# Differential attention, layer norm, expert-choice routing and a mixture-of-experts FFN

A Trainium2 kernel in raw Bass, and a series of changes to it. Each change is traced through the code, then its result is given.

Each compute engine runs the same `slot(h, i, ...)` schedule over `H` heads, with fixed lags between the stages of a query tile, and semaphore counts carry the order between engines. The printed schedule fits B = 2 and `TPH` = 16: two layer norms are written out, and the slots of `AT_LN`, 18 to 22, must lie in `range(TPH, TPH + LAG_Y)` with N a multiple of 512. The tensor engine forms most products as three matmuls on high and low parts; its products and transposes go into the PSUM buffers `ring`, `t_ps`, `u_ps` and `o_ps`; the scalar engine, the vector engine and Pool split, normalise and add the results into `xres`. The tail slots already normalise batch 0; after them come the transposes of `x1`, the gate matmuls into `o_ps`, a softmax over experts and a threshold search of `LEVELS` = 10 rounds. The chosen tokens then go through the expert FFN, and the weighted results are added into `acc_t`.

## The inputs

The reference program's inputs, by name, type and shape:

~~~text
L0_attn_X: float32 [2, 1024, 128]
L0_attn_Wq: float32 [2048, 128]
L0_attn_Wk: float32 [2048, 128]
L0_attn_Wv: float32 [2048, 128]
L0_attn_Wo: float32 [128, 2048]
L0_attn_lambda_q1: float32 [8, 128]
L0_attn_lambda_k1: float32 [8, 128]
L0_attn_lambda_q2: float32 [8, 128]
L0_attn_lambda_k2: float32 [8, 128]
L0_attn_rms_scale: float32 [256]
L0_ffn_gate_w: float32 [128, 8]
L0_ffn_w1: float32 [8, 128, 512]
L0_ffn_w2: float32 [8, 512, 128]
~~~

## The kernel

This version passes the check below. Parts that the changes do not touch are left out, as marked.

~~~python
import concourse.bass as bass
from concourse import mybir
from contextlib import ExitStack
import math
F32 = mybir.dt.float32
F32R = mybir.dt.float32r
I32 = mybir.dt.int32
ALU = mybir.AluOpType
ACT = mybir.ActivationFunctionType
AX = mybir.AxisListType
def need(eng, sem, value):
    if isinstance(value, int) and value <= 0:
        return
    eng.wait_ge(sem, value)
def build(nc, X, Wq, Wk, Wv, Wo, lq1, lk1, lq2, lk2, rms_scale, gate_w, w1, w2, out):
    B, N, D = X.shape
    H, DH = lq1.shape
    DV = 2 * DH
    E = gate_w.shape[1]
    F = w1.shape[2]
    P = 128
    QT = N // P
    KT = N // P
    TPH = B * QT
    GT = 4
    GPH = TPH // GT
    NC = 512
    NCH = N // NC
    PER = KT // GT
    CAP = int(2.0 * N / E)
    LAMBDA_INIT = 0.8 - 0.6 * math.exp(-0.3)
    SCALE = 1.0 / math.sqrt(DH)
    EPS = 1e-5
    WWN = DV + D
    FT = F // P
    FD = FT // 2
    CT = CAP // P
    SL = B * CAP
    assert CAP % P == 0 and SL == NC
    R = B * E
    REP = P // R
    LB = REP.bit_length() - 1
    LEVELS = 30 // LB
    LAG_T = 1
    LAG_U = 6
    LAG_O = 10
    LAG_Y = 11
    AT_QB, AT_WT, AT_WP, AT_M, AT_QA = (1, 2), 4, 6, 9, (11, 13)
    AT_LN = (18, 19, 20, 21, 22)
    AT_WW = 10
    ctx = ExitStack()
    with ctx:
        def sb(name, shape, dt=F32):
            return ctx.enter_context(nc.sbuf_tensor(name, shape, dt))
        def ps(name, shape, dt=F32):
            return ctx.enter_context(nc.psum_tensor(name, shape, dt))
        def sem(name):
            return ctx.enter_context(nc.semaphore(name))
# ... lines 59 to 152 left out
        w_dram = nc.dram_tensor("w_dram", (R, N), F32).ap()
        slot_dram = nc.dram_tensor("slot_dram", (R, N), F32).ap()
# ... lines 155 to 161 left out
        const_ready = sem("const_ready")
        xt_ready, xt_hi_done, xt_split = sem("xt_ready"), sem("xt_hi_done"), sem("xt_split")
        xk_hi_done, xk_split = sem("xk_hi_done"), sem("xk_split")
        lam_prod, lam_sum, lam_exp, lam_diag, lam_ps = (
            sem("lam_prod"), sem("lam_sum"), sem("lam_exp"), sem("lam_diag"), sem("lam_ps"))
        lam_ready, lam_head, rms_ready = sem("lam_ready"), sem("lam_head"), sem("rms_ready")
        m_ready, m_hi_done, m_split = sem("m_ready"), sem("m_hi_done"), sem("m_split")
        q_ready, q_hi_done, q_split = sem("q_ready"), sem("q_hi_done"), sem("q_split")
        wt_ready, wt_hi_done, wt_split = sem("wt_ready"), sem("wt_hi_done"), sem("wt_split")
        wp_ready, wp_hi_done, wp_split, ww_installed = (
            sem("wp_ready"), sem("wp_hi_done"), sem("wp_split"), sem("ww_installed"))
        scores_ready, negmax_ready, prob_ready = sem("scores_ready"), sem("negmax_ready"), sem("prob_ready")
        rs2_ready, coef_ready, attn_ready = sem("rs2_ready"), sem("coef_ready"), sem("attn_ready")
        t_ready, t_copied, at_hi_done, at_split = sem("t_ready"), sem("t_copied"), sem("at_hi_done"), sem("at_split")
        u_ready, u_hi_done, u_split = sem("u_ready"), sem("u_hi_done"), sem("u_split")
        s1sq_ready = sem("s1sq_ready")
        o_ready, ssq_ready, es1_ready, var_ready, fac_ready, y_added = (
            sem("o_ready"), sem("ssq_ready"), sem("es1_ready"), sem("var_ready"), sem("fac_ready"), sem("y_added"))
        out_done = sem("out_done")
        eps_ready, ln_sum, ln_mean, ln_cent, ln_sq, ln_ssq, ln_var, ln_fac, ln_done = (
            sem("eps_ready"), sem("ln_sum"), sem("ln_mean"), sem("ln_cent"), sem("ln_sq"), sem("ln_ssq"),
            sem("ln_var"), sem("ln_fac"), sem("ln_done"))
        gate_in, x1t_ready, x1t_copied, x1_hi_done, x1_split = (
            sem("gate_in"), sem("x1t_ready"), sem("x1t_copied"), sem("x1_hi_done"), sem("x1_split"))
        gate_ready, gate_step, gate_exp, rows_ready, rows_copied = (
            sem("gate_ready"), sem("gate_step"), sem("gate_exp"),
            sem("rows_ready"), sem("rows_copied"))
        topk_const, base_ready, cand_ready, cnt_ready, hit_ready, votes_ready, step_ready = (
            sem("topk_const"), sem("base_ready"), sem("cand_ready"), sem("cnt_ready"), sem("hit_ready"),
            sem("votes_ready"), sem("step_ready"))
        next_ready, tie_step, w_stored, slots_stored = (
# ... lines 193 to 206 left out
        def q_index(h, which, m):
            return 4 * h + (2 if which == "b" else 0) + m
        def o_bank(r, last):
            if not last or r < TPH - LAG_O:
                return o_ps[:, :]
            return ring[r % 4 // 2][:, (r % 2) * NC:(r % 2 + 1) * NC]
        def exists(h, r, first):
            return not (first and r < 0)
        block = ctx.enter_context(nc.Block())
        def heads(eng, slot):
            for i in range(TPH):
                slot(0, i, True, False, False)
            with eng.Fori(1, H - 1) as h:
                for i in range(TPH):
                    slot(h, i, False, False, False)
            for i in range(TPH):
                slot(H - 1, i, False, True, False)
            for i in range(TPH, TPH + LAG_Y):
                slot(H - 1, i, False, True, True)
        def experts(eng, step_of):
            step_of(0, True, False)
            step_of(1, False, False)
            with eng.Fori(2, E - 2) as e:
                step_of(e, False, False)
            step_of(E - 2, False, False)
            step_of(E - 1, False, False)
            step_of(E, False, True)
        def is_at(e, n):
            return isinstance(e, int) and e == n
        @block.sync
        def _(sp):
# ... lines 238 to 244 left out
            def load_qk(h):
                sp.dma_start(wq_s[:, :, :], wq_v[bass.ds(h, 1)].rearrange("a e m d -> (a e) m d")).then_inc(qk_in, 16)
                sp.dma_start(wk_s[:, :, :], wk_v[bass.ds(h, 1)].rearrange("a e m d -> (a e) m d")).then_inc(qk_in, 16)
            def load_vo(h):
                sp.dma_start(wv_s[:, :, :], wv_v[bass.ds(h, 1)].rearrange("a e m d -> (a e) m d")).then_inc(vo_in, 16)
                sp.dma_start(wo_s[:, :], wo_v[bass.ds(h, 1)].rearrange("a d e -> (a d) e")).then_inc(vo_in, 16)
# ... lines 251 to 263 left out
            def load_w1(e):
                sp.dma_start(w1_raw, w1[bass.ds(e, 1)].rearrange("a c f -> (a c) f")).then_inc(w1_in, 16)
            def load_w2(e):
                sp.dma_start(w2_raw.rearrange("p (f c) -> p f c", f=FT),
                             w2_v[bass.ds(e, 1)].rearrange("a p f c -> (a p) f c")).then_inc(w2_in, 16)
            def load_row(dst, rows_d, e, b, came):
                src = rows_d.rearrange("(b e) n -> b e n", b=B)[b][bass.ds(e, 1), :]
                sp.dma_start(dst[:, b * N:(b + 1) * N],
                             src.rearrange("a n -> (a n)").partition_broadcast(P)).then_inc(came[b], 16)
            sp.wait_ge(at_split, H * TPH)
            load_w1(0)
            load_w2(0)
            sp.wait_ge(rows_copied, 1)
            sp.dma_start(w_dram, rows[0:P:REP, :]).then_inc(w_stored, 16)
            sp.wait_ge(tie_step, 8)
            sp.dma_start(slot_dram, cum[0:P:REP, :]).then_inc(slots_stored, 16)
            sp.wait_ge(slots_stored, 16)
            sp.wait_ge(slot_tok_ready, 1)
# ... lines 282 to 286 left out
            def next_w1(e):
                sp.wait_ge(w1_split, e)
                load_w1(e)
            def next_w2(e):
                sp.wait_ge(w2_split, e)
                load_w2(e)
            def next_slots(e):
                for b in range(B):
                    sp.wait_ge(sca_ready, 2 * (e - 1) + b + 1)
                    load_row(slot_of, slot_dram, e, b, slots_in)
            def next_weights(e):
                for b in range(B):
                    sp.wait_ge(prod_ready, NCH * (B * (e - 1) + b + 1))
                    load_row(weights, w_dram, e, b, w_in)
# ... lines 301 to 318 left out
        def _(pool):
# ... lines 320 to 327 left out
            pool.wait_ge(eps_ready, 1)
            def ln_factors(n):
                c = slice((n % B) * QT, (n % B + 1) * QT)
                pool.wait_ge(ln_ssq, n + 1)
                pool.tensor_tensor(stat[:, 1, c], stat[:, 1, c], ln_eps[:, c], ALU.add).then_inc(ln_var, 1)
                pool.wait_ge(ln_var, n + 1)
                pool.tensor_tensor(stat[:, 2, c], stat[:, 1, c], neg_half[:, c], ALU.pow).then_inc(ln_fac, 1)
            for b in range(B):
                pool.wait_ge(xk_hi_done, b + 1)
                s = slice(b * QT, (b + 1) * QT)
                pool.tensor_tensor(xk_lo[:, s, :], xres[:, s, :], xk_hi[:, s, :].bitcast(F32),
                                   ALU.subtract).then_inc(xk_split, 1)
            def slot(h, i, first, last, tail):
                t = TPH * h + i
                r = i - LAG_T
                if exists(h, r, first) and r < TPH:
                    tt, par, g = t - LAG_T, r % 2, (r // GT) % 2
                    need(pool, t_copied, tt + 1)
                    gabs = GPH * h + r // GT
                    if not (first and r // GT < 2):
                        pool.wait_ge(u_ready, gabs - 1)
                    s1 = psum1[:, r % TPH:r % TPH + 1]
                    pool.tensor_tensor(s1sq[:, r % TPH:r % TPH + 1], s1, s1, ALU.mult).then_inc(s1sq_ready, 1)
                    c = slice((r % GT) * P, (r % GT + 1) * P)
                    src = at32[:, par, :].rearrange("p (k q) -> p k q", q=P)
                    pool.tensor_scalar(at_hi[:, g, :, c], src, 1.0, 0.0, ALU.mult, ALU.add).then_inc(at_hi_done, 1)
                r = i - LAG_O
                if exists(h, r, first) and r < TPH:
                    tt, par = t - LAG_O, r % 2
                    pool.wait_ge(s1sq_ready, tt + 1)
                    need(pool, var_ready, tt - 1)
                    pool.tensor_tensor(es1[:, par:par + 1], s1sq[:, r % TPH:r % TPH + 1], eps_c[:, 0:1],
                                       ALU.mult).then_inc(es1_ready, 1)
                    pool.wait_ge(es1_ready, tt + 1)
                    pool.wait_ge(ssq_ready, tt + 1)
                    pool.tensor_tensor(var_o[:, par:par + 1], ssq[:, par:par + 1], es1[:, par:par + 1],
                                       ALU.add).then_inc(var_ready, 1)
                    need(pool, y_added, tt - 1)
                    pool.wait_ge(var_ready, tt + 1)
                    pool.tensor_tensor(fac[:, par:par + 1], var_o[:, par:par + 1], neg_half[:, 0:1],
                                       ALU.pow).then_inc(fac_ready, 1)
                r = i - LAG_T
                if exists(h, r, first) and r < TPH:
                    tt = t - LAG_T
                    pool.wait_ge(at_hi_done, tt + 1)
                    pool.tensor_tensor(at_lo[:, g, :, c], src, at_hi[:, g, :, c].bitcast(F32),
                                       ALU.subtract).then_inc(at_split, 1)
                if tail and i == AT_LN[3]:
                    ln_factors(0)
            heads(pool, slot)
            pool.memset(grp[:, :], 1.0).then_inc(topk_const, 1)
            pool.memset(base[:, :], 0).then_inc(topk_const, 1)
            pool.memset(pw[:, :], float(2 ** (LB * (LEVELS - 1)))).then_inc(topk_const, 1)
            pool.iota(jcur[:, :], pattern=[[0, 1]], base=0, channel_multiplier=1).then_inc(topk_const, 1)
            by_group = grp[:, :].rearrange("p (g j) -> p g j", j=REP)
            pool.wait_ge(topk_const, 4)
            pool.affine_select(out=by_group, in_=by_group, compare_op=ALU.is_ge, fill=0.0, base=0,
                               pattern=[[-REP, R], [0, REP]], channel_multiplier=1).then_inc(topk_const, 1)
            pool.wait_ge(topk_const, 5)
            pool.affine_select(out=by_group, in_=by_group, compare_op=ALU.is_ge, fill=0.0, base=REP - 1,
                               pattern=[[REP, R], [0, REP]], channel_multiplier=-1).then_inc(topk_const, 1)
            pool.iota(slot_row_i[:, :], pattern=[[1, CAP]], base=1, channel_multiplier=0).then_inc(topk_const, 1)
            pool.iota(slot_col_i[:, :], pattern=[[P, CT]], base=1, channel_multiplier=1).then_inc(topk_const, 1)
            for n in range(1, B):
                ln_factors(n)
            for b in range(B):
                s = slice(b * QT, (b + 1) * QT)
                pool.wait_ge(x1_hi_done, b + 1)
                pool.tensor_tensor(x1_lo[:, s, :], x1[:, s, :], x1_hi[:, s, :].bitcast(F32),
                                   ALU.subtract).then_inc(x1_split, 1)
            def w_lower(raw, hi, lo, hi_done, split, e):
                pool.wait_ge(hi_done, e + 1)
                pool.tensor_tensor(lo, raw.rearrange("p (f c) -> p f c", c=P), hi.bitcast(F32),
                                  ALU.subtract).then_inc(split, 1)
            w_lower(w1_raw, w1_hi, w1_lo, w1_hi_done, w1_split, 0)
            w_lower(w2_raw, w2_hi, w2_lo, w2_hi_done, w2_split, 0)
            def add_out(e):
                for k in range(B * NCH):
                    n = B * NCH * e + k
                    pool.wait_ge(prod_ready, n + 1)
                    c = slice(k * NC, (k + 1) * NC)
                    pool.tensor_tensor(acc_t[:, c], acc_t[:, c], prod[:, k % 2, :], ALU.add).then_inc(acc_added, 1)
            def ffn(e, first, tail):
                if not tail:
                    for f in range(FD, FT):
                        pool.wait_ge(g_hi_done, FT * e + f + 1)
                        pool.tensor_tensor(g_lo[:, f, :], gelu[:, f, :], g_hi[:, f, :].bitcast(F32),
                                           ALU.subtract).then_inc(g_split_p, 1)
                    if not is_at(e, E - 1):
                        w_lower(w1_raw, w1_hi, w1_lo, w1_hi_done, w1_split, e + 1)
# ... lines 418 to 425 left out
        def _(act):
# ... lines 427 to 429 left out
            def q_round(h, which, maps=(0, 1)):
                for m in maps:
                    b = 1 if which == "b" else 0
                    for c in range(NCH):
                        cols = slice(c * NC, (c + 1) * NC)
                        act.wait_ge(q_ready, NCH * q_index(h, which, m) + c + 1)
                        act.activation(q_hi[:, b, m, cols], ring[m][:, cols], ACT.Copy).then_inc(q_hi_done, 1)
            def ln_squares(n):
                b = n % B
                act.wait_ge(ln_cent, n + 1)
                act.activation(sq[:, b * QT:(b + 1) * QT, :], x1[:, b * QT:(b + 1) * QT, :],
                               ACT.Square).then_inc(ln_sq, 1)
            q_round(0, "a")
            act.wait_ge(lam_sum, 2)
            act.activation(lam_s[:, 2:4], lam_s[:, 0:2], ACT.Exp).then_inc(lam_exp, 1)
            def slot(h, i, first, last, tail):
                t = TPH * h + i
                def q_rounds(m):
                    if not tail and i == AT_QB[m]:
                        q_round(h, "b", (m,))
                    if not last and i == AT_QA[m]:
                        q_round(h + 1, "a", (m,))
                r = i - LAG_O
                if r % GT == 0 and exists(h, r, first) and r < TPH:
                    g = GPH * h + r // GT
                    need(act, u_ready, g + 1)
                    need(act, o_ready, GT * g)
                    act.activation(u_hi[:, :], u_ps[:, :], ACT.Copy).then_inc(u_hi_done, 1)
                if not tail:
                    par = i % 2
                    for m in range(2):
                        need(act, negmax_ready, 2 * t + m + 1)
                        need(act, attn_ready, t - 1)
                        if m == 0:
                            need(act, s1sq_ready, t - TPH + 1)
                        sums = psum1[:, i:i + 1] if m == 0 else psum2[:, par:par + 1]
                        act.activation(prob[:, par, m, :], ring[m][:, :], ACT.Exp, bias=negmax[:, par, m:m + 1],
                                       accum_out=sums).then_inc(prob_ready, 1)
                q_rounds(0)
                r = i - LAG_T
                if exists(h, r, first) and r < TPH:
                    tt = t - LAG_T
                    act.wait_ge(t_ready, tt + 1)
                    need(act, at_split, tt - 1)
                    act.activation(at32[:, r % 2, :], t_ps[:, :], ACT.Copy).then_inc(t_copied, 1)
                q_rounds(1)
                r = i - LAG_O
                if exists(h, r, first) and r < TPH:
                    tt, par = t - LAG_O, r % 2
                    act.wait_ge(o_ready, tt + 1)
                    need(act, var_ready, tt - 1)
                    need(act, ssq_ready, tt - 1)
                    act.activation(osq[:, par, :], o_bank(r, last)[:, 0:DV], ACT.Square,
                                   accum_out=ssq[:, par:par + 1]).then_inc(ssq_ready, 1)
                if tail and i == AT_LN[1]:
                    ln_squares(0)
            heads(act, slot)
            for n in range(1, B):
                ln_squares(n)
            for b in range(B):
                act.wait_ge(x1t_ready, b + 1)
                act.activation(acc_t[:, b * N:(b + 1) * N], x1t_ps[b][:, :], ACT.Copy).then_inc(x1t_copied, 1)
            for b in range(B):
                s = slice(b * QT, (b + 1) * QT)
                act.activation(x1_hi[:, s, :], x1[:, s, :], ACT.Copy).then_inc(x1_hi_done, 1)
            act.wait_ge(gate_step, 2)
            act.activation(pr[:, :, :], pr[:, :, :], ACT.Exp).then_inc(gate_exp, 1)
            act.activation(gelu_first[:, :], eps_c[:, :], ACT.Gelu).then_inc(ticked, 1)
            def w_round(raw, hi, came, used, hi_done, e):
                act.wait_ge(came, 16 * (e + 1))
                if not is_at(e, 0):
                    act.wait_ge(*used)
                act.activation(hi, raw.rearrange("p (f c) -> p f c", c=P), ACT.Copy).then_inc(hi_done, 1)
            def xs_copy(e):
                for part, (dst, src) in enumerate(((xs_hi, u_ps), (xs_lo, o_ps))):
                    act.wait_ge(xs_ready, 2 * (e + 1))
                    if part == 0 and not is_at(e, 0):
                        act.wait_ge(up_ready, FT * e)
                    act.activation(dst[:, :], src[:, :], ACT.Copy).then_inc(xs_copied, 1)
            w_round(w1_raw, w1_hi, w1_in, None, w1_hi_done, 0)
            w_round(w2_raw, w2_hi, w2_in, None, w2_hi_done, 0)
            xs_copy(0)
            def ffn(e, first, tail):
                if tail:
                    return
# ... lines 515 to 543 left out
        def _(dve):
# ... lines 545 to 548 left out
            for b in range(B):
                c = slice(b * N, (b + 1) * N)
                dve.wait_ge(xt_hi_done, b + 1)
                dve.tensor_tensor(xt_lo[:, c], ring[b][:, :], xt_hi[:, c].bitcast(F32),
                                  ALU.subtract).then_inc(xt_split, 1)
            def m_parts(h):
                dve.wait_ge(m_ready, h + 1)
                src = ring[0][:, 0:2 * D].rearrange("p (m d) -> p m d", m=2)
                dve.tensor_scalar(m_hi[:, :, :], src, SCALE, None, ALU.mult).then_inc(m_hi_done, 1)
                dve.wait_ge(m_hi_done, h + 1)
                dve.scalar_tensor_tensor(out=m_lo[:, :, :], in0=src, scalar=SCALE, in1=m_hi[:, :, :].bitcast(F32),
                                         op0=ALU.mult, op1=ALU.subtract).then_inc(m_split, 1)
            def q_parts(h, which, maps=(0, 1)):
                for m in maps:
                    b = 1 if which == "b" else 0
                    for c in range(NCH):
                        cols = slice(c * NC, (c + 1) * NC)
                        dve.wait_ge(q_hi_done, NCH * q_index(h, which, m) + c + 1)
                        dve.tensor_tensor(q_lo[:, b, m, cols], ring[m][:, cols], q_hi[:, b, m, cols].bitcast(F32),
                                          ALU.subtract).then_inc(q_split, 1)
            def layer_norm(n):
                b = n % B
                s = slice(b * QT, (b + 1) * QT)
                rows_n = x1[:, s, :]
                src = rows_n if n < B else ring[b][:, :].rearrange("p (t d) -> p t d", d=D)
                def wide(a):
                    return a.unsqueeze(2).broadcast_to([P, QT, D])
                dve.reduce_sum(stat[:, 0, s], src, AX.X).then_inc(ln_sum, 1)
                dve.wait_ge(ln_sum, n + 1)
                dve.tensor_scalar(stat[:, 3, s], stat[:, 0, s], 1.0 / D, None, ALU.mult).then_inc(ln_mean, 1)
                dve.wait_ge(ln_mean, n + 1)
                dve.tensor_tensor(rows_n, src, wide(stat[:, 3, s]), ALU.subtract).then_inc(ln_cent, 1)
            def layer_norm_sums(n):
                s = slice((n % B) * QT, (n % B + 1) * QT)
                dve.wait_ge(ln_sq, n + 1)
                dve.reduce_sum(stat[:, 1, s], sq[:, s, :], AX.X).then_inc(ln_ssq, 1)
            def layer_norm_end(n):
                s = slice((n % B) * QT, (n % B + 1) * QT)
                dve.wait_ge(ln_fac, n + 1)
                dve.scalar_tensor_tensor(out=x1[:, s, :], in0=x1[:, s, :], scalar=math.sqrt(D),
                                         in1=stat[:, 2, s].unsqueeze(2).broadcast_to([P, QT, D]),
                                         op0=ALU.mult, op1=ALU.mult).then_inc(ln_done, 1)
# ... lines 591 to 606 left out
            def slot(h, i, first, last, tail):
                t = TPH * h + i
                par = i % 2
                def head_lambda():
                    need(dve, coef_ready, t)
                    dve.tensor_copy(neglam_h[:, :], neglam[:, bass.ds(h, 1)]).then_inc(lam_head, 1)
                if i == 0 and not first:
                    head_lambda()
                def row_max(m):
                    dve.wait_ge(scores_ready, 2 * t + m + 1)
                    need(dve, prob_ready, 2 * (t - 2) + m + 1)
                    dve.tensor_reduce(negmax[:, par, m:m + 1], ring[m][:, :], axis=AX.X, op=ALU.max,
                                      negate=True).then_inc(negmax_ready, 1)
# ... lines 620 to 627 left out
                if r % GT == 0 and exists(h, r, first) and r < TPH:
                    g = GPH * h + r // GT
                    dve.wait_ge(u_hi_done, g + 1)
                    dve.tensor_tensor(u_lo[:, :], u_ps[:, :], u_hi[:, :].bitcast(F32),
                                      ALU.subtract).then_inc(u_split, 1)
                if not tail:
                    row_max(1)
                if first and i == 0:
# ... lines 636 to 638 left out
                    dve.tensor_scalar(rms_c[:, :], rms_raw[:, :], (1.0 - LAMBDA_INIT) * math.sqrt(DV), None,
                                      ALU.mult).then_inc(rms_ready, 1)
                    dve.wait_ge(rms_ready, 1)
                    dve.wait_ge(lam_ready, 1)
                    head_lambda()
                r = i - LAG_Y
                if exists(h, r, first) and r < TPH:
                    tt = t - LAG_Y
                    dve.wait_ge(fac_ready, tt + 1)
                    dst = xres[:, r % TPH, :]
                    dve.scalar_tensor_tensor(out=dst, in0=o_bank(r, last)[:, DV:WWN], scalar=fac[:, r % 2:r % 2 + 1],
                                             in1=dst, op0=ALU.mult, op1=ALU.add).then_inc(y_added, 1)
                def q_lower(m):
                    if not tail and i == AT_QB[m]:
                        q_parts(h, "b", (m,))
                    if not last and i == AT_QA[m]:
                        q_parts(h + 1, "a", (m,))
# ... lines 656 to 658 left out
                if not tail and i == AT_WP:
# ... lines 660 to 662 left out
                    dve.tensor_tensor(wwn_lo[:, DV:WWN], ring[0][:, 0:D], wwn_hi[:, DV:WWN].bitcast(F32),
                                      ALU.subtract).then_inc(wp_split, 1)
                if not tail and i == AT_WT:
                    dve.wait_ge(wt_ready, h + 1)
# ... lines 667 to 669 left out
                    dve.tensor_tensor(wwn_lo[:, 0:DV], ring[1][:, 0:DV], wwn_hi[:, 0:DV].bitcast(F32),
                                      ALU.subtract).then_inc(wt_split, 1)
                    for m in range(2):
                        dve.tensor_scalar(wot_s[:, m, :], ring[1][:, NC + m * D:NC + (m + 1) * D],
                                          rms_c[:, m:m + 1], None, ALU.mult).then_inc(wt_split, 1)
                if not tail:
                    dve.wait_ge(prob_ready, 2 * t + 2)
                    if i == 0:
                        dve.wait_ge(lam_head, h + 1)
                    dve.reciprocal(rs2[:, par:par + 1], psum2[:, par:par + 1]).then_inc(rs2_ready, 1)
                    dve.wait_ge(rs2_ready, t + 1)
                    dve.tensor_scalar(coef[:, par:par + 1], rs2[:, par:par + 1], psum1[:, i:i + 1],
                                      neglam_h[:, :], ALU.mult, ALU.mult).then_inc(coef_ready, 1)
                    dve.wait_ge(coef_ready, t + 1)
                    need(dve, t_ready, t - 1)
                    dve.scalar_tensor_tensor(out=attn[:, par, :], in0=prob[:, par, 1, :],
                                             scalar=coef[:, par:par + 1], in1=prob[:, par, 0, :],
                                             op0=ALU.mult, op1=ALU.add).then_inc(attn_ready, 1)
                q_lower(1)
                if tail and i == AT_LN[0]:
                    dve.wait_ge(y_added, TPH * (H - 1) + QT)
                    layer_norm(0)
                if tail and i == AT_LN[2]:
                    layer_norm_sums(0)
                if tail and i == AT_LN[4]:
                    layer_norm_end(0)
            heads(dve, slot)
            dve.wait_ge(y_added, H * TPH)
            layer_norm(1)
            layer_norm_sums(1)
            layer_norm_end(1)
            lg = o_ps[:, 0:QT * R].rearrange("p (t b e) -> p (t b) e", b=B, e=E)
            pv = pr[:, :, :].rearrange("p t (b e) -> p (t b) e", e=E)
            def over_e(a):
                return a.unsqueeze(2).broadcast_to([P, TPH, E])
            dve.wait_ge(gate_ready, 1)
            dve.tensor_reduce(pst[:, 0, :], lg, axis=AX.X, op=ALU.max).then_inc(gate_step, 1)
            dve.wait_ge(gate_step, 1)
            dve.tensor_tensor(pv, lg, over_e(pst[:, 0, :]), ALU.subtract).then_inc(gate_step, 1)
            dve.wait_ge(gate_exp, 1)
            dve.reduce_sum(pst[:, 1, :], pv, AX.X).then_inc(gate_step, 1)
            dve.wait_ge(gate_step, 3)
            dve.reciprocal(pst[:, 2, :], pst[:, 1, :]).then_inc(gate_step, 1)
            dve.wait_ge(gate_step, 4)
            dve.tensor_tensor(pr_rep.rearrange("p (t e j) -> p t e j", e=E, j=REP),
                              pv.unsqueeze(3).broadcast_to([P, TPH, E, REP]),
                              pst[:, 2, :].unsqueeze(2).unsqueeze(3).broadcast_to([P, TPH, E, REP]),
                              ALU.mult).then_inc(gate_step, 1)
            dve.wait_ge(rows_ready, 1)
            dve.tensor_copy(rows, t_ps[:, :]).then_inc(rows_copied, 1)
            dve.wait_ge(topk_const, 8)
            dve.tensor_copy(slot_row[:, :], slot_row_i[:, :]).then_inc(slot_tok_copied, 1)
            dve.tensor_copy(slot_col[:, :], slot_col_i[:, :]).then_inc(slot_tok_copied, 1)
            dve.tensor_scalar(jcur[:, :], jcur[:, :], REP - 1, LB * (LEVELS - 1), ALU.bitwise_and,
                              ALU.logical_shift_left).then_inc(next_ready, 1)
            dve.wait_ge(rows_copied, 1)
            with dve.Fori(0, LEVELS) as lv:
                dve.wait_ge(next_ready, 1 + 3 * lv)
                dve.tensor_tensor(cand[:, :], base[:, :], jcur[:, :], ALU.bitwise_or).then_inc(cand_ready, 1)
                dve.wait_ge(cand_ready, lv + 1)
                dve.tensor_scalar(tie, rows, cand[:, :].bitcast(F32), None, ALU.is_ge, ALU.add,
                                  accum_out=cnt[:, :]).then_inc(cnt_ready, 1)
                dve.tensor_scalar(jcur[:, :], jcur[:, :], LB, None,
                                  ALU.logical_shift_right).then_inc(next_ready, 1)
                dve.wait_ge(cnt_ready, lv + 1)
                dve.tensor_scalar(hit[:, :], cnt[:, :], CAP - 0.5, None, ALU.is_ge).then_inc(hit_ready, 1)
                dve.wait_ge(votes_ready, lv + 1)
                dve.tensor_scalar(step[:, :], u_ps[:, 0:1], -1.0, pw[:, :], ALU.add,
                                  ALU.mult).then_inc(step_ready, 1)
                dve.wait_ge(step_ready, lv + 1)
                dve.tensor_tensor(base[:, :], base[:, :], step[:, :], ALU.bitwise_or).then_inc(next_ready, 1)
                dve.tensor_scalar(pw[:, :], pw[:, :], 1.0 / REP, None, ALU.mult).then_inc(next_ready, 1)
            dve.wait_ge(next_ready, 1 + 3 * LEVELS)
            thr = base[:, :].bitcast(F32)
            dve.tensor_scalar(tie, rows, thr, None, ALU.is_gt, ALU.add, accum_out=cnt_gt[:, :]).then_inc(tie_step, 1)
            dve.wait_ge(tie_step, 1)
            dve.tensor_scalar(free_n[:, :], cnt_gt[:, :], -1.0, float(CAP), ALU.mult, ALU.add).then_inc(tie_step, 1)
            dve.tensor_scalar(tie, rows, thr, None, ALU.is_equal).then_inc(tie_step, 1)
            dve.wait_ge(tie_step, 3)
            dve.tensor_tensor_scan(cum, tie, tie, 0.0, ALU.add, ALU.max).then_inc(tie_step, 1)
            dve.wait_ge(tie_step, 4)
            dve.scalar_tensor_tensor(out=tie, in0=cum, scalar=free_n[:, :], in1=tie, op0=ALU.is_gt,
                                     op1=ALU.mult).then_inc(tie_step, 1)
            dve.wait_ge(tie_step, 5)
            dve.scalar_tensor_tensor(out=tie, in0=rows, scalar=thr, in1=tie, op0=ALU.is_ge,
                                     op1=ALU.subtract).then_inc(tie_step, 1)
            dve.wait_ge(tie_step, 6)
            dve.tensor_tensor_scan(cum, tie, tie, 0.0, ALU.add, ALU.max).then_inc(tie_step, 1)
            dve.wait_ge(tie_step, 7)
            dve.tensor_tensor(cum, cum, tie, ALU.mult).then_inc(tie_step, 1)
            def gather_ones(e):
                for b in range(B):
# ... lines 762 to 771 left out
            def scatter_ones(e):
                for b in range(B):
                    dve.wait_ge(slots_in[b], 16 * (e + 1))
                    need(dve, out_ready, B * NCH * (e - 1) + NCH * (b + 1))
                    dve.tensor_copy(tick[:, b:b + 1], slot_col[:, 0:1]).then_inc(ticked, 1)
                    for j in range(CT):
                        last_c = dve.tensor_scalar(sca[:, b, j, :], slot_of[:, b * N:(b + 1) * N],
                                                   slot_col[:, j:j + 1], None, ALU.is_equal)
                    last_c.then_inc(sca_ready, 1)
            def weighted(e):
                for k in range(B * NCH):
                    n, b = B * NCH * e + k, k // NCH
                    if k % NCH == 0:
                        dve.wait_ge(w_in[b], 16 * (e + 1))
                    dve.wait_ge(out_ready, n + 1)
                    need(dve, acc_added, n - 1)
                    dve.tensor_tensor(prod[:, k % 2, :], ring[1][:, (k % 2) * NC:(k % 2 + 1) * NC],
                                      weights[:, k * NC:(k + 1) * NC], ALU.mult).then_inc(prod_ready, 1)
            dve.wait_ge(slot_tok_ready, 1)
            dve.tensor_copy(slot_tok[:, :, :], t_ps[:, :].rearrange("p (t r j) -> p t r j", r=R, j=REP)[:, :, :, 0]
                            ).then_inc(slot_tok_copied, 1)
            dve.wait_ge(slot_tok_copied, 3)
            gather_ones(0)
            gather_ones(1)
            def ffn(e, first, tail):
                if not tail:
                    for f in range(FD):
                        dve.wait_ge(g_hi_done, FT * e + f + 1)
                        dve.tensor_tensor(g_lo[:, f, :], gelu[:, f, :], g_hi[:, f, :].bitcast(F32),
                                          ALU.subtract).then_inc(g_split, 1)
                    if not is_at(e, E - 2) and not is_at(e, E - 1):
                        gather_ones(e + 2)
# ... lines 804 to 819 left out
        def _(pe):
# ... lines 821 to 826 left out
            def three(dst, a_hi, a_lo, b_hi, b_lo, start=True, stop=True):
                pe.matmul(dst, a_hi, b_hi, start=start, stop=False)
                pe.matmul(dst, a_hi, b_lo, start=False, stop=False)
                return pe.matmul(dst, a_lo, b_hi, start=False, stop=stop)
            def m_product(h):
                pe.wait_ge(qk_in, 32 * (h + 1))
                for m in range(2):
                    last_m = pe.matmul(ring[0][:, m * D:(m + 1) * D], wq_s[:, m, :], wk_s[:, m, :],
                                       start=True, stop=True)
                last_m.then_inc(m_ready, 1)
            def q_product(h, which, maps=(0, 1)):
                b = 1 if which == "b" else 0
                for m in maps:
                    for c in range(NCH):
                        cols = slice(b * N + c * NC, b * N + (c + 1) * NC)
                        three(ring[m][:, c * NC:(c + 1) * NC], m_hi[:, m, :], m_lo[:, m, :],
                              xt_hi[:, cols], xt_lo[:, cols]).then_inc(q_ready, 1)
# ... lines 844 to 848 left out
            def slot(h, i, first, last, tail):
# ... lines 850 to 878 left out
                if exists(h, r, first) and r < TPH:
                    tt = t - LAG_T
                    pe.wait_ge(attn_ready, tt + 1)
                    need(pe, t_copied, tt)
                    for k in range(KT):
# ... lines 884 to 887 left out
                def times_x(k0, k1, r=r):
                    b, gb = (r % TPH) // QT, (r // GT) % 2
                    for k in range((r % GT) * PER + k0, (r % GT) * PER + k1):
                        last_u = three(u_ps[:, :], xk_hi[:, b * KT + k, :], xk_lo[:, b * KT + k, :],
                                       at_hi[:, gb, k, :], at_lo[:, gb, k, :],
                                       start=(k == 0), stop=(k == KT - 1))
                    return last_u
                if exists(h, r, first) and r < TPH:
# ... lines 896 to 898 left out
                    if j == 0:
                        pe.wait_ge(at_split, GT * (g + 1))
                        need(pe, u_split, g)
                    times_x(0, PER // 2)
# ... lines 903 to 918 left out
                if exists(h, r, first) and r < TPH:
                    last_u = times_x(PER // 2, PER)
                    if r % GT == GT - 1:
                        last_u.then_inc(u_ready, 1)
                r = i - LAG_O
                if exists(h, r, first) and r < TPH:
# ... lines 925 to 934 left out
                    elif i >= TPH + 4:
                        pe.wait_ge(y_added, tt - 3)
                    q = slice(j * P, (j + 1) * P)
                    three(o_bank(r, last)[:, 0:WWN], u_hi[:, q], u_lo[:, q], ww_hi[:, :], ww_lo[:, :]).then_inc(o_ready, 1)
                put_in = [i == AT_QB[1] and not tail, i == AT_QA[1] and not last, i == AT_WT and not tail]
                if any(put_in):
                    pe.wait_ge(prob_ready, 2 * t + 2)
                if put_in[0]:
                    q_product(h, "b", (1,))
                if put_in[1]:
                    q_product(h + 1, "a", (1,))
                if put_in[2]:
                    pe.wait_ge(vo_in, 32 * (h + 1))
                    for m in range(2):
                        pe.transpose(ring[1][:, m * P:(m + 1) * P], wv_s[:, m, :], ident[:, :])
                    for m in range(2):
                        last_w = pe.transpose(ring[1][:, NC + m * P:NC + (m + 1) * P], wo_s[:, m * P:(m + 1) * P],
                                              ident[:, :])
                    last_w.then_inc(wt_ready, 1)
            heads(pe, slot)
            for b in range(B):
                pe.wait_ge(ln_done, b + 1)
                for j in range(QT):
                    last_t = pe.transpose(x1t_ps[b][:, j * P:(j + 1) * P], x1[:, b * QT + j, :], ident[:, :])
                last_t.then_inc(x1t_ready, 1)
            pe.wait_ge(gate_in, 16)
            pe.wait_ge(x1t_copied, B)
            for b in range(B):
                for j in range(QT):
                    last_g = pe.matmul(o_ps[:, j * R + b * E:j * R + (b + 1) * E],
                                       acc_t[:, b * N + j * P:b * N + (j + 1) * P], gate_s[:, :],
                                       start=True, stop=True)
            last_g.then_inc(gate_ready, 1)
            pe.wait_ge(gate_step, 5)
            for j in range(QT):
                last_r = pe.transpose(t_ps[:, j * P:(j + 1) * P], pr_rep[:, j * P:(j + 1) * P], ident[:, :])
            last_r.then_inc(rows_ready, 1)
            pe.wait_ge(topk_const, 6)
            with pe.Fori(0, LEVELS) as lv:
                pe.wait_ge(hit_ready, lv + 1)
                pe.matmul(u_ps[:, 0:1], grp[:, :], hit[:, :], start=True, stop=True).then_inc(votes_ready, 1)
            pe.wait_ge(tie_step, 8)
            for j in range(QT):
# ... lines 978 to 989 left out
            def up(e):
                pe.wait_ge(w1_split, e + 1)
                pe.wait_ge(xs_copied, 2 * (e + 1))
                for f in range(FT):
                    need(pe, gelu_ready, FT * e + f - 1)
                    three(ring[0][:, (f % 2) * SL:(f % 2 + 1) * SL], w1_hi[:, f, :], w1_lo[:, f, :],
                          xs_hi[:, :], xs_lo[:, :]).then_inc(up_ready, 1)
# ... lines 997 to 1007 left out
            def y_slots(e):
                pe.wait_ge(yt_copied, e + 1)
                need(pe, y_split, e)
                for j in range(B * CT):
                    last_t = pe.transpose(t_ps[:, NC + j * P:NC + (j + 1) * P], yt[:, j * P:(j + 1) * P],
                                          ident[:, :])
                last_t.then_inc(y_ready, 1)
# ... lines 1015 to 1028 left out
            gather(0)
            def ffn(e, first, tail):
                if not tail:
                    up(e)
# ... lines 1033 to 1046 left out
_INS = ["L0_attn_X", "L0_attn_Wq", "L0_attn_Wk", "L0_attn_Wv", "L0_attn_Wo", "L0_attn_lambda_q1",
        "L0_attn_lambda_k1", "L0_attn_lambda_q2", "L0_attn_lambda_k2", "L0_attn_rms_scale",
        "L0_ffn_gate_w", "L0_ffn_w1", "L0_ffn_w2"]
def kernel(**inputs):
# ... lines 1051 to 1055 left out
    for name in _INS:
        a = np.ascontiguousarray(inputs[name])
        arrays[f"in_{name}"] = a
        args.append(nc.dram_tensor(f"in_{name}", a.shape, mybir.dt.from_np(a.dtype), kind="ExternalInput").ap())
    shape = inputs["L0_attn_X"].shape
    out = nc.dram_tensor("out_x", shape, F32, kind="ExternalOutput").ap()
# ... lines 1062 to 1065 left out
~~~

## The check

Each version is built for the chip and then run in the instruction-level simulator with its race detector on. The run must end, and the outputs must be finite and agree with the reference within bounds. A version can fail by a data race (a PSUM bank conflict among them), a semaphore race, a deadlock, NaN or inf, wrong values, a read of memory that it has not written, or a refusal by the build. The simulator fills memory that was never written with NaN and refuses most reads of bytes that still belong to an earlier tile.

## Change 1, to the kernel above

~~~diff
--- before.py
+++ after.py
@@ -952,14 +952,13 @@
                                               ident[:, :])
                     last_w.then_inc(wt_ready, 1)
             heads(pe, slot)
+            pe.wait_ge(gate_in, 16)
             for b in range(B):
                 pe.wait_ge(ln_done, b + 1)
                 for j in range(QT):
                     last_t = pe.transpose(x1t_ps[b][:, j * P:(j + 1) * P], x1[:, b * QT + j, :], ident[:, :])
                 last_t.then_inc(x1t_ready, 1)
-            pe.wait_ge(gate_in, 16)
-            pe.wait_ge(x1t_copied, B)
-            for b in range(B):
+                pe.wait_ge(x1t_copied, b + 1)
                 for j in range(QT):
                     last_g = pe.matmul(o_ps[:, j * R + b * E:j * R + (b + 1) * E],
                                        acc_t[:, b * N + j * P:b * N + (j + 1) * P], gate_s[:, :],
~~~

The tensor engine now waits for `gate_in` first and, in one loop over batches, transposes a batch of `x1`, waits for that batch's `x1t_copied` and issues its gate matmuls. Two things are to be checked: whether `x1t_copied` can reach `b + 1` before the next batch is transposed, and whether every earlier reader of `o_ps` has finished when batch 0's gate matmuls write it.

After `heads(pe, slot)` batch 0 waits for `ln_done` >= 1, which `layer_norm_end(0)` sends in tail slot 22 from `ln_squares(0)` in slot 19 and `ln_factors(0)` in slot 21. Eight transposes then raise `x1t_ready` to 1. Before its copies the scalar engine runs `ln_squares(1)`, waiting for `ln_cent` >= 2; the vector engine raises that in `layer_norm(1)`, behind its own `y_added` count from the heads. So `x1t_copied` reaches 1 without any transpose of batch 1. The load behind `gate_in` is in left-out lines; no printed line ties it to a transpose.

In the last head `o_bank` returns `o_ps` only for `r < TPH - LAG_O`, tiles 0 to 5; tiles 6 to 15 use `ring`. A tile has two readers: the scalar engine's `Square`, counted by `ssq_ready`, and the vector engine's `y_added` instruction, which waits for `fac_ready`, computed by Pool from `ssq`. `layer_norm(0)` waits for `y_added` >= `TPH * (H - 1) + QT`, so both have finished tiles 0 to 7. `ln_done` >= 1 follows that wait, and batch 0's gate matmuls follow `ln_done`. `gate_ready` still comes from the last matmul of batch 1.

Verdict: it passes the check.

Result: the version passed the check.

## Change 2, on top of change 1

~~~diff
--- before.py
+++ after.py
@@ -174,7 +174,7 @@
         rs2_ready, coef_ready, attn_ready = sem("rs2_ready"), sem("coef_ready"), sem("attn_ready")
         t_ready, t_copied, at_hi_done, at_split = sem("t_ready"), sem("t_copied"), sem("at_hi_done"), sem("at_split")
         u_ready, u_hi_done, u_split = sem("u_ready"), sem("u_hi_done"), sem("u_split")
-        s1sq_ready = sem("s1sq_ready")
+        s1sq_ready, s1sq_last, last_hi_done = sem("s1sq_ready"), sem("s1sq_last"), sem("last_hi_done")
         o_ready, ssq_ready, es1_ready, var_ready, fac_ready, y_added = (
             sem("o_ready"), sem("ssq_ready"), sem("es1_ready"), sem("var_ready"), sem("fac_ready"), sem("y_added"))
         out_done = sem("out_done")
@@ -354,7 +354,10 @@
                 r = i - LAG_O
                 if exists(h, r, first) and r < TPH:
                     tt, par = t - LAG_O, r % 2
-                    pool.wait_ge(s1sq_ready, tt + 1)
+                    if last and r == TPH - 1:
+                        pool.wait_ge(s1sq_last, 1)
+                    else:
+                        pool.wait_ge(s1sq_ready, tt + 1)
                     need(pool, var_ready, tt - 1)
                     pool.tensor_tensor(es1[:, par:par + 1], s1sq[:, r % TPH:r % TPH + 1], eps_c[:, 0:1],
                                        ALU.mult).then_inc(es1_ready, 1)
@@ -367,7 +370,7 @@
                     pool.tensor_tensor(fac[:, par:par + 1], var_o[:, par:par + 1], neg_half[:, 0:1],
                                        ALU.pow).then_inc(fac_ready, 1)
                 r = i - LAG_T
-                if exists(h, r, first) and r < TPH:
+                if exists(h, r, first) and r < (TPH - 1 if last else TPH):
                     tt = t - LAG_T
                     pool.wait_ge(at_hi_done, tt + 1)
                     pool.tensor_tensor(at_lo[:, g, :, c], src, at_hi[:, g, :, c].bitcast(F32),
@@ -484,9 +487,9 @@
                 if tail and i == AT_LN[1]:
                     ln_squares(0)
             heads(act, slot)
-            for n in range(1, B):
-                ln_squares(n)
-            for b in range(B):
+            for b in range(B):
+                if b > 0:
+                    ln_squares(b)
                 act.wait_ge(x1t_ready, b + 1)
                 act.activation(acc_t[:, b * N:(b + 1) * N], x1t_ps[b][:, :], ACT.Copy).then_inc(x1t_copied, 1)
             for b in range(B):
@@ -686,6 +689,17 @@
                                              scalar=coef[:, par:par + 1], in1=prob[:, par, 0, :],
                                              op0=ALU.mult, op1=ALU.add).then_inc(attn_ready, 1)
                 q_lower(1)
+                if tail and i == TPH - 1 + LAG_T:
+                    g, c = (TPH // GT - 1) % 2, slice((GT - 1) * P, GT * P)
+                    src = at32[:, (TPH - 1) % 2, :].rearrange("p (k q) -> p k q", q=P)
+                    s1 = psum1[:, TPH - 1:TPH]
+                    dve.wait_ge(u_ready, GPH * (H - 1) + TPH // GT - 2)
+                    dve.wait_ge(t_copied, H * TPH)
+                    dve.tensor_copy(at_hi[:, g, :, c], src).then_inc(last_hi_done, 1)
+                    dve.tensor_tensor(s1sq[:, TPH - 1:TPH], s1, s1, ALU.mult).then_inc(s1sq_last, 1)
+                    dve.wait_ge(last_hi_done, 1)
+                    dve.tensor_tensor(at_lo[:, g, :, c], src, at_hi[:, g, :, c].bitcast(F32),
+                                      ALU.subtract).then_inc(at_split, 1)
                 if tail and i == AT_LN[0]:
                     dve.wait_ge(y_added, TPH * (H - 1) + QT)
                     layer_norm(0)
@@ -698,6 +712,11 @@
             layer_norm(1)
             layer_norm_sums(1)
             layer_norm_end(1)
+            dve.wait_ge(topk_const, 8)
+            dve.tensor_copy(slot_row[:, :], slot_row_i[:, :]).then_inc(slot_tok_copied, 1)
+            dve.tensor_copy(slot_col[:, :], slot_col_i[:, :]).then_inc(slot_tok_copied, 1)
+            dve.tensor_scalar(jcur[:, :], jcur[:, :], REP - 1, LB * (LEVELS - 1), ALU.bitwise_and,
+                              ALU.logical_shift_left).then_inc(next_ready, 1)
             lg = o_ps[:, 0:QT * R].rearrange("p (t b e) -> p (t b) e", b=B, e=E)
             pv = pr[:, :, :].rearrange("p t (b e) -> p (t b) e", e=E)
             def over_e(a):
@@ -717,11 +736,6 @@
                               ALU.mult).then_inc(gate_step, 1)
             dve.wait_ge(rows_ready, 1)
             dve.tensor_copy(rows, t_ps[:, :]).then_inc(rows_copied, 1)
-            dve.wait_ge(topk_const, 8)
-            dve.tensor_copy(slot_row[:, :], slot_row_i[:, :]).then_inc(slot_tok_copied, 1)
-            dve.tensor_copy(slot_col[:, :], slot_col_i[:, :]).then_inc(slot_tok_copied, 1)
-            dve.tensor_scalar(jcur[:, :], jcur[:, :], REP - 1, LB * (LEVELS - 1), ALU.bitwise_and,
-                              ALU.logical_shift_left).then_inc(next_ready, 1)
             dve.wait_ge(rows_copied, 1)
             with dve.Fori(0, LEVELS) as lv:
                 dve.wait_ge(next_ready, 1 + 3 * lv)
~~~

Work for the last attention tile is added to the vector engine, some of Pool's conditions and waits change, the scalar engine interleaves `ln_squares` with the `acc_t` copies, and the `slot_row`, `slot_col` and `jcur` setup moves earlier. Two things are to be checked: whether batch 0's `acc_t` copy can precede `ln_squares(1)` without a circular wait, and whether all writes of the last tile's `at_hi` and `s1sq` slices are ordered.

Tail slots 18 to 22 carry batch 0's norm from `ln_cent` to `ln_done` = 1, with `ln_squares(0)` inside the scalar engine's heads. `x1t_ready` = 1 and batch 0's copy follow. `ln_squares(1)` then needs `ln_cent` >= 2, which `layer_norm(1)` raises without waiting for that copy, so no circle forms.

The last tile is r = 15 of head H - 1, met at i = 16. There the vector engine's new block writes `at_hi[:, 1, :, 384:512]` and then `s1sq[:, 15:16]`. Pool's first condition is still `r < TPH`; only its `at_lo` block has `TPH - 1 if last else TPH`. Pool in slot 16 therefore also squares `psum1[:, 15:16]` into `s1sq[:, 15:16]`.

Both engines wait for the same counts, `t_copied` >= `H * TPH` and `u_ready` >= 4(H - 1) + 2, raised by the scalar and tensor engines. Pool waits for `s1sq_last` only at i = 25, after its write. The two writes of `s1sq` are unordered: a data race, although both store the same square. The `at_hi` slice is doubly written too, but Pool issues that copy after its `s1sq` multiply.

Verdict: it fails with a data race.

Result: the version failed with a data race.

~~~text
RaceCondition: Single-core race (core 0)
WRITE(s1sq) without proper synchronization with prior op WRITE(s1sq) which is DVE instruction #955, but this WRITE is only synchronized with DVE instructions through #952.
Prior Instruction I-3388 : DVE TensorTensor out=[dt.float32@s1sq_set+15:[[16, 128], [1, 1]]] in=[dt.float32@psum1_set+15:[[16, 128], [1, 1]], dt.float32@psum1_set+15:[[16, 128], [1, 1]]] op=AluOpType.mult  update:S[s1sq_last]++1
Current Instruction I-890 :  PL TensorTensor wait:S[u_ready]>=30 out=[dt.float32@s1sq_set+15:[[16, 128], [1, 1]]] in=[dt.float32@psum1_set+15:[[16, 128], [1, 1]], dt.float32@psum1_set+15:[[16, 128], [1, 1]]] op=AluOpType.mult  update:S[s1sq_ready]++1
~~~

## Change 3, on top of change 1

~~~diff
--- before.py
+++ after.py
@@ -174,7 +174,7 @@
         rs2_ready, coef_ready, attn_ready = sem("rs2_ready"), sem("coef_ready"), sem("attn_ready")
         t_ready, t_copied, at_hi_done, at_split = sem("t_ready"), sem("t_copied"), sem("at_hi_done"), sem("at_split")
         u_ready, u_hi_done, u_split = sem("u_ready"), sem("u_hi_done"), sem("u_split")
-        s1sq_ready = sem("s1sq_ready")
+        s1sq_ready, s1sq_last, last_hi_done = sem("s1sq_ready"), sem("s1sq_last"), sem("last_hi_done")
         o_ready, ssq_ready, es1_ready, var_ready, fac_ready, y_added = (
             sem("o_ready"), sem("ssq_ready"), sem("es1_ready"), sem("var_ready"), sem("fac_ready"), sem("y_added"))
         out_done = sem("out_done")
@@ -340,7 +340,7 @@
             def slot(h, i, first, last, tail):
                 t = TPH * h + i
                 r = i - LAG_T
-                if exists(h, r, first) and r < TPH:
+                if exists(h, r, first) and r < (TPH - 1 if last else TPH):
                     tt, par, g = t - LAG_T, r % 2, (r // GT) % 2
                     need(pool, t_copied, tt + 1)
                     gabs = GPH * h + r // GT
@@ -354,7 +354,10 @@
                 r = i - LAG_O
                 if exists(h, r, first) and r < TPH:
                     tt, par = t - LAG_O, r % 2
-                    pool.wait_ge(s1sq_ready, tt + 1)
+                    if last and r == TPH - 1:
+                        pool.wait_ge(s1sq_last, 1)
+                    else:
+                        pool.wait_ge(s1sq_ready, tt + 1)
                     need(pool, var_ready, tt - 1)
                     pool.tensor_tensor(es1[:, par:par + 1], s1sq[:, r % TPH:r % TPH + 1], eps_c[:, 0:1],
                                        ALU.mult).then_inc(es1_ready, 1)
@@ -367,7 +370,7 @@
                     pool.tensor_tensor(fac[:, par:par + 1], var_o[:, par:par + 1], neg_half[:, 0:1],
                                        ALU.pow).then_inc(fac_ready, 1)
                 r = i - LAG_T
-                if exists(h, r, first) and r < TPH:
+                if exists(h, r, first) and r < (TPH - 1 if last else TPH):
                     tt = t - LAG_T
                     pool.wait_ge(at_hi_done, tt + 1)
                     pool.tensor_tensor(at_lo[:, g, :, c], src, at_hi[:, g, :, c].bitcast(F32),
@@ -686,6 +689,17 @@
                                              scalar=coef[:, par:par + 1], in1=prob[:, par, 0, :],
                                              op0=ALU.mult, op1=ALU.add).then_inc(attn_ready, 1)
                 q_lower(1)
+                if tail and i == TPH - 1 + LAG_T:
+                    g, c = (TPH // GT - 1) % 2, slice((GT - 1) * P, GT * P)
+                    src = at32[:, (TPH - 1) % 2, :].rearrange("p (k q) -> p k q", q=P)
+                    s1 = psum1[:, TPH - 1:TPH]
+                    dve.wait_ge(u_ready, GPH * (H - 1) + TPH // GT - 2)
+                    dve.wait_ge(t_copied, H * TPH)
+                    dve.tensor_copy(at_hi[:, g, :, c], src).then_inc(last_hi_done, 1)
+                    dve.tensor_tensor(s1sq[:, TPH - 1:TPH], s1, s1, ALU.mult).then_inc(s1sq_last, 1)
+                    dve.wait_ge(last_hi_done, 1)
+                    dve.tensor_tensor(at_lo[:, g, :, c], src, at_hi[:, g, :, c].bitcast(F32),
+                                      ALU.subtract).then_inc(at_split, 1)
                 if tail and i == AT_LN[0]:
                     dve.wait_ge(y_added, TPH * (H - 1) + QT)
                     layer_norm(0)
@@ -698,6 +712,11 @@
             layer_norm(1)
             layer_norm_sums(1)
             layer_norm_end(1)
+            dve.wait_ge(topk_const, 8)
+            dve.tensor_copy(slot_row[:, :], slot_row_i[:, :]).then_inc(slot_tok_copied, 1)
+            dve.tensor_copy(slot_col[:, :], slot_col_i[:, :]).then_inc(slot_tok_copied, 1)
+            dve.tensor_scalar(jcur[:, :], jcur[:, :], REP - 1, LB * (LEVELS - 1), ALU.bitwise_and,
+                              ALU.logical_shift_left).then_inc(next_ready, 1)
             lg = o_ps[:, 0:QT * R].rearrange("p (t b e) -> p (t b) e", b=B, e=E)
             pv = pr[:, :, :].rearrange("p t (b e) -> p (t b) e", e=E)
             def over_e(a):
@@ -717,11 +736,6 @@
                               ALU.mult).then_inc(gate_step, 1)
             dve.wait_ge(rows_ready, 1)
             dve.tensor_copy(rows, t_ps[:, :]).then_inc(rows_copied, 1)
-            dve.wait_ge(topk_const, 8)
-            dve.tensor_copy(slot_row[:, :], slot_row_i[:, :]).then_inc(slot_tok_copied, 1)
-            dve.tensor_copy(slot_col[:, :], slot_col_i[:, :]).then_inc(slot_tok_copied, 1)
-            dve.tensor_scalar(jcur[:, :], jcur[:, :], REP - 1, LB * (LEVELS - 1), ALU.bitwise_and,
-                              ALU.logical_shift_left).then_inc(next_ready, 1)
             dve.wait_ge(rows_copied, 1)
             with dve.Fori(0, LEVELS) as lv:
                 dve.wait_ge(next_ready, 1 + 3 * lv)
~~~

The last attention tile's `at_hi`, `at_lo` and `s1sq` work moves from Pool to the vector engine, and the `slot_row`, `slot_col` and `jcur` setup moves ahead of the gate softmax. Two things are to be checked: whether `at_split`, now incremented by two engines, reaches each awaited value only after the data it stands for, and whether `topk_const` can reach 8 before anything later on the vector engine is needed.

Pool now raises `at_split` once for every tile but the last, `H * TPH - 1` times, and the vector engine raises it once. That one increment follows `t_copied` >= `H * TPH`, and the scalar copy behind that count waits for `at_split` >= `H * TPH - 2`. Up to that value every increment is Pool's, in tile order. The printed waits ask for `tt - 1`, which ends at `H * TPH - 2`, for multiples of `GT`, and for `H * TPH`. The last value needs all increments, and no printed wait asks for `H * TPH - 1`. The vector engine's `at_lo` subtract waits for `last_hi_done`, and `u_ready` >= 4(H - 1) + 2 means the earlier group in half 1 of `at_hi` has been read. The wait for `t_copied` can be met, because the vector engine raised `attn_ready` for the last tile in slot 15. Its write of `s1sq[:, 15:16]` follows Pool's read for tile 15 of head H - 2, whose `fac_ready` the vector engine awaited in slot 10, and Pool's read for the last tile waits for `s1sq_last`.

Pool raises `topk_const` to 8 after `heads(pool, slot)` with three memsets, three iotas and two `affine_select`s, waiting inside only for its own counts 4 and 5. `ln_factors(1)` is issued after them, and `layer_norm_end(1)`, ahead of the moved wait, already needs its `ln_fac`. Nothing later on the vector engine is required. `next_ready` still enters the loop at 1.

Verdict: it passes the check.

Result: the version passed the check.

## Change 4, on top of change 3

~~~diff
--- before.py
+++ after.py
@@ -487,9 +487,9 @@
                 if tail and i == AT_LN[1]:
                     ln_squares(0)
             heads(act, slot)
-            for n in range(1, B):
-                ln_squares(n)
-            for b in range(B):
+            for b in range(B):
+                if b > 0:
+                    ln_squares(b)
                 act.wait_ge(x1t_ready, b + 1)
                 act.activation(acc_t[:, b * N:(b + 1) * N], x1t_ps[b][:, :], ACT.Copy).then_inc(x1t_copied, 1)
             for b in range(B):
@@ -966,13 +966,14 @@
                                               ident[:, :])
                     last_w.then_inc(wt_ready, 1)
             heads(pe, slot)
-            pe.wait_ge(gate_in, 16)
             for b in range(B):
                 pe.wait_ge(ln_done, b + 1)
                 for j in range(QT):
                     last_t = pe.transpose(x1t_ps[b][:, j * P:(j + 1) * P], x1[:, b * QT + j, :], ident[:, :])
                 last_t.then_inc(x1t_ready, 1)
-                pe.wait_ge(x1t_copied, b + 1)
+            pe.wait_ge(gate_in, 16)
+            pe.wait_ge(x1t_copied, B)
+            for b in range(B):
                 for j in range(QT):
                     last_g = pe.matmul(o_ps[:, j * R + b * E:j * R + (b + 1) * E],
                                        acc_t[:, b * N + j * P:b * N + (j + 1) * P], gate_s[:, :],
~~~

The scalar engine copies batch 0 into `acc_t` before `ln_squares(1)`, and the tensor engine again transposes both batches before waiting for `gate_in` and `x1t_copied` and issuing all gate matmuls. Two things are to be checked: whether the waits on `ln_done`, `x1t_ready` and `ln_cent` form no cycle, and whether the bytes of `acc_t` for batch 0 are free when the copy writes them.

The tensor engine waits for `ln_done` >= 1, transposes batch 0 and raises `x1t_ready` to 1; that norm ran in tail slots 18 to 22 with `ln_squares(0)` in slot 19. It then stands at `ln_done` >= 2. The scalar engine copies batch 0 and runs `ln_squares(1)` on `ln_cent` = 2, raised by `layer_norm(1)` behind the vector engine's own `y_added`. `ln_sq` = 2 gives `ln_ssq`, Pool's `ln_fac` and `ln_done` = 2, then `x1t_ready` = 2 and the second copy. Every wait points to an earlier step, so there is no cycle, and `x1t_copied` reaches B = 2 for the gate matmuls.

The copy into `acc_t[:, 0:1024]` follows `x1t_ready` >= 1. That count puts it behind the tensor engine's head matmuls, which complete in program order, and behind the vector engine through slot 22, which had waited for the scalar engine's last `prob_ready`. The vector work still open, slots 23 to 26 and `layer_norm(1)`, uses `ring`, `xres`, `x1[:, 8:16, :]` and `stat`. Pool's slots 22 to 25 use `es1`, `var_o` and `fac`. The bytes are free, and the gate reads them only behind `x1t_copied` >= 2.

Verdict: it passes the check.

Result: the version passed the check.
